# A change to a kernel

A Trainium2 kernel in Tile for eight cores. Each change is traced through the code before it is run; then its result is given, and at the end why.

## The inputs

From the reference program:

~~~python
kernel_name = 'mk_seq_postln_d1_jaxref_r8_57fcf7'
~~~

The reference program's inputs, by name, type and shape, before any split over the cores:

~~~text
L0_attn_x: bfloat16 [8, 1024, 128]
L0_attn_W_up: bfloat16 [128, 512]
L0_attn_conv_w: bfloat16 [4, 256]
L0_attn_conv_b: bfloat16 [256]
L0_attn_Wq: bfloat16 [64, 4, 4]
L0_attn_Wk: bfloat16 [64, 4, 4]
L0_attn_Wv: bfloat16 [64, 4, 4]
L0_attn_W_ig: bfloat16 [768, 4]
L0_attn_b_ig: bfloat16 [4]
L0_attn_W_fg: bfloat16 [768, 4]
L0_attn_b_fg: bfloat16 [4]
L0_attn_norm_w: bfloat16 [256]
L0_attn_skip: bfloat16 [256]
L0_attn_W_down: bfloat16 [256, 128]
L0_ffn_gate_w: bfloat16 [16, 128]
L0_ffn_ws_in: bfloat16 [128, 128]
L0_ffn_vs_in: bfloat16 [128, 128]
L0_ffn_ws_out: bfloat16 [128, 128]
L0_ffn_e_win: bfloat16 [16, 128, 64]
L0_ffn_e_vin: bfloat16 [16, 128, 64]
L0_ffn_e_wout: bfloat16 [16, 64, 128]
~~~

## The kernel

This version passes the check below.

~~~python
import contextlib
import numpy as np
import ml_dtypes
import concourse.bass as bass
import concourse.tile as tile
from concourse import mybir
BF = mybir.dt.bfloat16
F32 = mybir.dt.float32
ACT = mybir.ActivationFunctionType
ALU = mybir.AluOpType
AX = mybir.AxisListType
NEG = -1.0e30
def input_shard_spec():
    return {"L0_attn_x": (("core_a", "core_b", "hbm"), None, None)}
def _consts():
    p = np.arange(128)
    ident = np.eye(128)
    cmat = ident - (p[:, None] // 64 == p[None, :] // 64) / 64.0
    bdmask = (p[:, None] // 4 == np.arange(32)[None, :]).astype(np.float64)
    stack_i = (p[:, None] % 32 == np.arange(32)[None, :]).astype(np.float64)
    maskneg = np.where(p[:, None] > p[None, :], NEG, 0.0)
    cb = np.concatenate([ident, cmat, bdmask, stack_i, maskneg], axis=1)
    sel_g = np.zeros((128, 8, 128))
    for c in range(8):
        for m in range(2):
            for hh in range(2):
                sel_g[m * 64 + c * 4 + 2 * m + hh, c, hh * 64:hh * 64 + 64] = 1
    tri = (p[:, None] <= p[None, :]).astype(np.float64)
    z1 = np.zeros((128, 1))
    o1 = np.ones((128, 1))
    k32 = np.arange(32)
    headsel = np.zeros((128, 128))
    dmask = np.zeros((128, 16))
    headsel[:32] = (k32[:, None] % 2) == (p[None, :] // 64)
    dmask[:32] = (k32[:, None] // 2) == np.arange(16)[None, :]
    sel32 = np.zeros((128, 32))
    sel32[:32] = np.eye(32)
    nmid = -((p // 32) % 2 == 1).astype(np.float64)[:, None]
    cf = np.concatenate([ident, z1, -tri, o1, tri, headsel, dmask, sel32, nmid], axis=1)
    return cb.astype(ml_dtypes.bfloat16), cf.astype(np.float32), sel_g.reshape(128, -1).astype(ml_dtypes.bfloat16)
def kernel(tc, ins, outs):
    nc = tc.nc
    PE, V, S, G, SP = nc.tensor, nc.vector, nc.scalar, nc.gpsimd, nc.sync
    out = outs[0][:]
    I = {k[3:]: v[:] for k, v in ins.items()}
    cb_np, cf_np, cs_np = _consts()
    cb_d = nc.inline_tensor(cb_np, name="cb_table")
    cf_d = nc.inline_tensor(cf_np, name="cf_table")
    cs_d = nc.inline_tensor(cs_np, name="cs_table")
    with contextlib.ExitStack() as st:
        cp = st.enter_context(tc.tile_pool(name="cp", bufs=1))
        wp = st.enter_context(tc.tile_pool(name="wp", bufs=3))
        fp = st.enter_context(tc.tile_pool(name="fp", bufs=7))
        pp = st.enter_context(tc.psum_pool(name="pp", bufs=3))
        dp = st.enter_context(tc.tile_pool(name="dp", bufs=1, space=bass.MemoryType.DRAM))
        st.enter_context(tc.manual_schedule(engines={mybir.EngineType.PE, mybir.EngineType.Activation, mybir.EngineType.Pool}))
        def bank(dtype=F32, tag="x"):
            return pp.tile([128, 512 if dtype == F32 else 1024], dtype, tag=tag, name=tag, bufs=6 if tag == "x" else 2)
        def ct(shape, dtype, name):
            return cp.tile(shape, dtype, name=name, tag=name)
        def mm(o, l, r, start=True, stop=True, grp=False):
            PE.matmul(o, l, r, start=start, stop=stop, skip_group_check=grp)
        x_sb = ct([128, 4, 2, 128], BF, "x_sb")
        xv = I["attn_x"][0].rearrange("(q p j) d -> p q j d", q=4, p=128, j=2)
        cb = ct([128, cb_np.shape[1]], BF, "cb")
        cf = ct([128, cf_np.shape[1]], F32, "cf")
        w_up = ct([128, 512], BF, "w_up")
        cs = ct([128, 8, 128], BF, "cs")
        cw = ct([128, 1024], BF, "cw")
        convb = ct([128, 2], BF, "convb")
        w3 = ct([128, 3, 2, 4], BF, "w3")
        wg = ct([128, 6, 8], BF, "wg")
        bg = ct([1, 8], BF, "bg")
        nw = ct([128, 2], BF, "nw")
        sk = ct([128, 2], BF, "sk")
        w_dn = ct([128, 2, 128], BF, "w_dn")
        gw = ct([16, 128], BF, "gw")
        win = ct([128, 18, 64], BF, "win")
        vin = ct([128, 18, 64], BF, "vin")
        wout = ct([128, 9, 128], BF, "wout")
        S.preload_act_table_set("silu_and_others")
        ones = ct([128, 512], BF, "ones")
        V.memset(cw[:], 0.0)
        V.memset(ones[:], 1.0)
        SP.dma_start(out=x_sb[:, 0:2], in_=xv[:, 0:2])
        S.dma_start(out=cw[0:1, :], in_=I["attn_conv_w"].flatten().unsqueeze(0))
        SP.dma_start(out=w_up[:], in_=I["attn_W_up"])
        S.dma_start(out=cb[:], in_=cb_d[:])
        SP.dma_start(out=x_sb[:, 2:4], in_=xv[:, 2:4])
        for i, n in enumerate(("attn_Wq", "attn_Wk", "attn_Wv")):
            (S, SP, S)[i].dma_start(out=w3[:, i], in_=I[n].rearrange("(m g) o d -> (g o) m d", m=2))
        SP.dma_start(out=wg[:, :, 0:4], in_=I["attn_W_ig"].rearrange("(k p) h -> p k h", p=128))
        SP.dma_start(out=wg[:, :, 4:8], in_=I["attn_W_fg"].rearrange("(k p) h -> p k h", p=128))
        xTp = ct([128, 3 + 1024], BF, "xTp")
        G.memset(xTp[:, 0:3], 0.0)
        G.dma_start(out=convb[:], in_=I["attn_conv_b"].rearrange("(m p) -> p m", m=2))
        G.dma_start(out=bg[:, 0:4], in_=I["attn_b_ig"].unsqueeze(0))
        G.dma_start(out=bg[:, 4:8], in_=I["attn_b_fg"].unsqueeze(0))
        SP.dma_start(out=cf[:], in_=cf_d[:])
        SP.dma_start(out=cs[:].rearrange("p c m -> p (c m)"), in_=cs_d[:])
        G.dma_start(out=nw[:], in_=I["attn_norm_w"].rearrange("(m p) -> p m", m=2))
        G.dma_start(out=sk[:], in_=I["attn_skip"].rearrange("(m p) -> p m", m=2))
        SP.dma_start(out=w_dn[:], in_=I["attn_W_down"].rearrange("(m p) d -> p m d", m=2))
        SP.dma_start(out=gw[:], in_=I["ffn_gate_w"])
        SP.dma_start(out=win[:, 16:18], in_=I["ffn_ws_in"].rearrange("d (e h) -> d e h", e=2))
        SP.dma_start(out=vin[:, 16:18], in_=I["ffn_vs_in"].rearrange("d (e h) -> d e h", e=2))
        SP.dma_start(out=wout[:, 8], in_=I["ffn_ws_out"])
        SP.dma_start(out=win[:, 0:16], in_=I["ffn_e_win"].rearrange("e d h -> d e h"))
        SP.dma_start(out=vin[:, 0:16], in_=I["ffn_e_vin"].rearrange("e d h -> d e h"))
        SP.dma_start(out=wout[:, 0:8], in_=I["ffn_e_wout"].rearrange("(j e) h d -> (e h) j d", e=2))
        ident, cmat = cb[:, 0:128], cb[:, 128:256]
        bdmask, stack_i, maskneg = cb[:, 256:288], cb[:, 288:320], cb[:, 320:448]
        eye0_f, ntri1_f, tri_f = cf[:, 0:129], cf[:, 129:258], cf[:, 258:386]
        identf = cf[:, 0:128]
        headsel_f, dmask_f = cf[0:32, 386:514], cf[0:32, 514:530]
        sel32_f, nmid = cf[:, 530:562], cf[:, 562:563]
        v_sb = ct([128, 8, 4, 65], BF, "v_sb")
        G.memset(v_sb[:, :, :, 64:65], 1.0)
        negc = ct([128, 128], F32, "negc")
        G.memset(negc[:], NEG)
        eps5 = ct([128, 1], F32, "eps5")
        G.memset(eps5[:], 1e-5)
        mhalf = ct([128, 8], F32, "mhalf")
        G.memset(mhalf[:], -0.5)
        rA = ct([1, 2, 4, 9], F32, "rA")
        G.memset(rA[:], NEG)
        one1 = ct([1, 1], F32, "one1")
        G.memset(one1[:], 1.0)
        t = bank(tag="op")
        for _ in range(6):
            mm(t[:], ones[:, 0:128], ones[:])
        wc = ct([128, 2, 4, 128], BF, "wc")
        tw = [bank(), bank()]
        for m in range(2):
            mm(tw[m][:].rearrange("p (k c) -> p k c", k=4), ones[:, 0:128], cw[:].rearrange("p (k m c) -> p m k c", k=4, m=2)[:, m])
        for m in range(2):
            V.tensor_tensor(wc[:, m], tw[m][:].rearrange("p (k c) -> p k c", k=4),
                            w_up[:, m * 128:(m + 1) * 128].unsqueeze(1).to_broadcast([128, 4, 128]), ALU.mult)
        def xtr(h):
            t = bank(BF)
            for q in range(2):
                for j in range(2):
                    PE.transpose(t[:, (q * 2 + j) * 128:(q * 2 + j + 1) * 128], x_sb[:, 2 * h + q, j, :], ident)
            S.copy(
                xTp[:, 3 + h * 512:3 + (h + 1) * 512].rearrange("d (q p j) -> d q p j", q=2, j=2),
                t[:, 0:512].rearrange("d (q j p) -> d q p j", q=2, j=2),
            )
        xT = xTp[:, 3:3 + 1024]
        szT = ct([128, 2, 1024], BF, "szT")
        xaT = ct([128, 2, 1024], BF, "xaT")
        bT = ct([128, 2, 1024], BF, "bT")
        def zproj(h):
            hs = slice(h * 512, (h + 1) * 512)
            for m in range(2):
                t = bank()
                mm(t[:], w_up[:, 256 + m * 128:256 + (m + 1) * 128], xT[:, hs])
                S.activation(szT[:, m, hs], t[:], ACT.Silu)
        def conv(h, m):
            t = bank()
            for i in range(4):
                mm(t[:], wc[:, m, i], xTp[:, h * 512 + i:h * 512 + i + 512], i == 0, i == 3)
            hs = slice(h * 512, (h + 1) * 512)
            S.activation(xaT[:, m, hs], t[:], ACT.Silu, bias=convb[:, m:m + 1])
        bd = ct([128, 6, 32, 4], BF, "bd")
        def BD(i, m):
            return bd[:, i * 2 + m].rearrange("p g d -> p (g d)")
        xtr(0)
        G.tensor_tensor(
            bd[:],
            w3[:].rearrange("p a m d -> p (a m) d").unsqueeze(2).to_broadcast([128, 6, 32, 4]),
            bdmask.unsqueeze(1).unsqueeze(3).to_broadcast([128, 6, 32, 4]),
            ALU.mult,
        )
        xtr(1)
        conv(0, 0)
        conv(0, 1)
        zproj(0)
        asb = ct([128, 2, 128], BF, "asb")
        mvt = ct([128, 2, 128], BF, "mvt")
        wgx = ct([128, 2, 8], BF, "wgx")
        wgv = ct([128, 2, 8], BF, "wgv")
        wupT = ct([128, 2, 128], BF, "wupT")
        wuv = ct([128, 264], BF, "wuv")
        tb = bank(BF)
        for m in range(2):
            PE.transpose(tb[:, m * 128:(m + 1) * 128], w_up[:, m * 128:(m + 1) * 128], ident)
        V.tensor_copy(wupT[:].rearrange("p m c -> p (m c)"), tb[:, 0:256])
        conv(1, 0)
        tf, tg = bank(), bank()
        for m in range(2):
            mm(tf[:, m * 128:(m + 1) * 128], BD(2, m), cmat)
            mm(tf[:, 256 + m * 128:256 + (m + 1) * 128], BD(0, m), BD(1, m))
        for m in range(2):
            mm(tg[:, 16 + m * 8:24 + m * 8], BD(2, m), wg[:, 4 + m, :])
        for m in range(2):
            mm(tg[:, m * 8:8 + m * 8], BD(0, m), wg[:, m, :], True, False)
            mm(tg[:, m * 8:8 + m * 8], BD(1, m), wg[:, 2 + m, :], False, True)
        V.tensor_copy(wgv[:].rearrange("p m c -> p (m c)"), tg[:, 16:32])
        V.tensor_copy(mvt[:].rearrange("p m c -> p (m c)"), tf[:, 0:256])
        V.tensor_copy(wgx[:].rearrange("p m c -> p (m c)"), tg[:, 0:16])
        V.tensor_scalar(asb[:].rearrange("p m c -> p (m c)"), tf[:, 256:512], 0.125, None, ALU.mult)
        zproj(1)
        conv(1, 1)
        t = bank()
        for m in range(2):
            mm(t[:, 256:264], wupT[:, m], wgv[:, m], m == 0, m == 1)
        for m in range(2):
            mm(t[:, m * 128:(m + 1) * 128], wupT[:, m], mvt[:, m])
        V.tensor_copy(wuv[:], t[:, 0:264])
        kt = ct([128, 8, 256], BF, "kt")
        def ktrans(cq):
            t = bank(BF)
            for ci in range(4):
                c = cq * 4 + ci
                for m in range(2):
                    PE.transpose(t[:, (ci * 2 + m) * 128:(ci * 2 + m + 1) * 128], xaT[:, m, c * 128:(c + 1) * 128], ident)
            V.tensor_copy(kt[:, 4 * cq:4 * cq + 4].rearrange("p c k -> p (c k)"), t[:, 0:1024])
        wds = ct([128, 2, 2, 128], BF, "wds")
        rx = ct([128, 144], BF, "rx")
        rw = ct([128, 4, 144], BF, "rw")
        sumg = ct([128, 16], F32, "sumg")
        wdT = ct([128, 4, 128], BF, "wdT")
        for a, wgt in ((0, nw), (1, sk)):
            for m in range(2):
                G.tensor_scalar(wds[:, a, m], w_dn[:, m], wgt[:, m:m + 1], None, ALU.mult)
        G.tensor_copy(rx[:, 0:128], ident)
        G.tensor_copy(rw[:, :, 0:128], wds[:].rearrange("p a m c -> p (a m) c"))
        def router_weights():
            tb = bank(BF)
            PE.transpose(tb[:, 512:528], gw[:], ident[0:16, 0:16])
            for a in range(2):
                for m in range(2):
                    k = (a * 2 + m) * 128
                    PE.transpose(tb[:, k:k + 128], wds[:, a, m], ident)
            V.tensor_scalar(rx[:, 128:144], tb[:, 512:528], -0.5, None, ALU.mult)
            V.tensor_copy(wdT[:].rearrange("p m c -> p (m c)"), tb[:, 0:512])
            t = bank()
            mm(t[:, 64:80], ones[:, 0:128], rx[:, 128:144])
            for k in range(4):
                mm(t[:, k * 16:(k + 1) * 16], wdT[:, k], rx[:, 128:144])
            V.tensor_copy(rw[:, :, 128:144], t[:, 0:64].rearrange("p (m e) -> p m e", m=4))
            V.tensor_copy(sumg[:], t[:, 64:80])
        ktrans(0)
        G.tensor_tensor(bT[:, 0], xaT[:, 0], szT[:, 0], ALU.mult)
        gp = bank()
        gpc = gp[:, 0:64].rearrange("p (t c h) -> p c t h", t=2, c=8)
        mm(gpc, ones[0:1, 0:128], bg[:].rearrange("o (t h) -> o t h", t=2).unsqueeze(1).to_broadcast([1, 8, 2, 4]), True, False, True)
        for c in range(8):
            mm(gpc[:, c], xT[:, c * 128:(c + 1) * 128], wuv[:, 256:264], False, False, True)
        for m in range(2):
            for c in range(8):
                mm(gpc[:, c], xaT[:, m, c * 128:(c + 1) * 128], wgx[:, m], False, m == 1 and c == 7, True)
        gv = gp[:, 0:64].rearrange("p (t k) -> p t k", t=2)
        S.preload_act_table_set("natural_log_exp_and_others")
        ig4 = ct([128, 4, 32], F32, "ig4")
        ex = ct([128, 32], F32, "ex")
        S.activation(ex[:], gv[:, 1], ACT.Abs)
        V.tensor_copy(ig4[:], gv[:, 0].unsqueeze(1).to_broadcast([128, 4, 32]))
        S.activation(ex[:], ex[:], ACT.Exp, scale=-1.0)
        S.activation(ex[:], ex[:], ACT.Ln, bias=1.0)
        lf4 = ct([128, 4, 32], F32, "lf4")
        V.scalar_tensor_tensor(
            lf4[:], gv[:, 1].unsqueeze(1).to_broadcast([128, 4, 32]), 0.0,
            ex[:].unsqueeze(1).to_broadcast([128, 4, 32]), ALU.min, ALU.subtract)
        lf4f = lf4[:].rearrange("p r k -> p (r k)")
        ig4f = ig4[:].rearrange("p r k -> p (r k)")
        qT = ct([128, 2, 1024], BF, "qT")
        def vproj(cp_):
            t = bank()
            for ci in range(2):
                c = cp_ * 2 + ci
                mm(t[:, ci * 256:(ci + 1) * 256], xT[:, c * 128:(c + 1) * 128], wuv[:, 0:256])
            S.copy(v_sb[:, 2 * cp_:2 * cp_ + 2, :, 0:64].rearrange("p c h d -> p (c h) d"),
                   t[:].rearrange("p (k d) -> p k d", d=64))
        def qproj(h, m):
            t = bank()
            hs = slice(h * 512, (h + 1) * 512)
            mm(t[:], asb[:, m], xaT[:, m, hs])
            S.copy(qT[:, m, hs], t[:])
        router_weights()
        qproj(0, 0)
        qproj(0, 1)
        alb = bank(tag="op")
        mm(alb[:, 0:129], ig4f, eye0_f, True, False)
        mm(alb[:, 0:129], lf4f, ntri1_f, False, True)
        alT = ct([128, 129], F32, "alT")
        V.tensor_copy(alT[:], alb[:, 0:129])
        cm = ct([128, 128], F32, "cm")
        V.tensor_tensor_scan(cm[:], alT[:, 0:128], negc[:], NEG, ALU.max, ALU.max)
        bb = bank(tag="op")
        mm(bb[:, 0:128], lf4f, tri_f)
        vproj(0)
        vproj(1)
        rp = bank()
        mm(rp[0:1, 32:64], alT[:, 128:129], sel32_f)
        mm(rp[0:1, 0:32], cm[:, 127:128], sel32_f)
        V.tensor_copy(
            rA[:, :, :, 1:9].rearrange("o t h c -> o t c h"),
            rp[0:1, 0:64].rearrange("o (t c h) -> o t c h", t=2, c=8),
        )
        prow = ct([1, 4, 9], F32, "prow")
        V.tensor_tensor_scan(
            prow[:].rearrange("o h c -> o (h c)"),
            rA[:, 0].rearrange("o h c -> o (h c)"),
            rA[:, 1].rearrange("o h c -> o (h c)"), NEG, ALU.max, ALU.add)
        prep = ct([1, 4, 8, 4], F32, "prep")
        V.tensor_copy(prep[:], prow[:, :, 0:8].rearrange("o h c -> o c h").unsqueeze(1).to_broadcast([1, 4, 8, 4]))
        qproj(1, 0)
        qproj(1, 1)
        rq = bank()
        mm(rq[:, 0:1], prep[:].rearrange("o r c h -> o (r c h)"), one1[:])
        pc = ct([128, 1], F32, "pc")
        V.tensor_copy(pc[:], rq[:, 0:1])
        nml = ct([128, 128], F32, "nml")
        V.tensor_scalar(nml[:], cm[:], pc[:, 0:1], -1.0, ALU.max, ALU.mult)
        mhi = ct([128, 128], BF, "mhi")
        V.tensor_copy(mhi[:], nml[:])
        mst = ct([128, 128], BF, "mst")
        V.scalar_tensor_tensor(mst[:], mhi[:], nmid, nml[:], ALU.mult, ALU.add)
        ec = ct([128, 2], F32, "ec")
        V.tensor_scalar(ec[:, 0:1], cm[:, 127:128], pc[:, 0:1], -1.0, ALU.max, ALU.mult)
        ahi = ct([128, 128], BF, "ahi")
        ast = ct([128, 128], BF, "ast")
        G.tensor_copy(ahi[:], alT[:, 0:128])
        amd = ct([128, 128], F32, "amd")
        G.tensor_scalar(amd[:], ahi[:], nmid, None, ALU.mult)
        G.tensor_tensor(ast[:], amd[:], alT[:, 0:128], ALU.add)
        md = ct([32, 128], F32, "md")
        V.tensor_tensor(md[:], nml[0:32], bb[0:32, 0:128], ALU.subtract)
        we = ct([32, 2, 128], F32, "we")
        S.activation(we[:, 0], alT[0:32, 0:128], ACT.Exp, bias=ec[0:32, 0:1])
        S.activation(ec[:, 1:2], pc[:], ACT.Exp, bias=ec[:, 0:1])
        S.activation(we[:, 1], md[:], ACT.Exp)
        dk = ct([32, 16], F32, "dk")
        V.tensor_scalar(dk[:], dmask_f, ec[0:32, 1:2], None, ALU.mult)
        D = ct([128, 4, 2, 512], BF, "D")
        dps = {}
        def decay_a(i):
            t = dps[i] = [bank(), bank()]
            for r in range(2):
                mm(t[r][:].rearrange("p (k s) -> p k s", s=128), ident,
                   maskneg.unsqueeze(1).to_broadcast([128, 4, 128]), True, False, True)
            for r in range(2):
                rows = slice(r * 64, r * 64 + 64)
                sel = stack_i[rows, i * 8:(i + 1) * 8].rearrange("p (k r) -> p k r", r=2)[:, :, r:r + 1]
                mm(t[r][:].rearrange("p (k s) -> p k s", s=128), ast[rows, :], sel.to_broadcast([64, 4, 128]), False, False, True)
        def decay_b(i):
            t = dps[i]
            for k in range(4):
                for r in range(2):
                    rows = slice(r * 64, r * 64 + 64)
                    kk = i * 8 + 2 * k + r
                    mm(t[r][:, k * 128:(k + 1) * 128], stack_i[rows, kk:kk + 1].to_broadcast([64, 128]), mst[rows, :], False, k == 3, True)
            for r in range(2):
                S.activation(D[:, i, r], t[r][:], ACT.Exp)
        P = ct([128, 4, 2, 2, 2, 128], BF, "P")
        def scores(i):
            t = [bank(), bank()]
            for ci in range(2):
                c = i * 2 + ci
                for hp in range(2):
                    for r in range(2):
                        rows = slice(r * 64, r * 64 + 64)
                        o = (ci * 2 + hp) * 128
                        mm(t[r][:, o:o + 128], xaT[rows, hp, c * 128:(c + 1) * 128], qT[rows, hp, c * 128:(c + 1) * 128])
            for r in range(2):
                V.tensor_tensor(P[:, i, r].rearrange("p c h s -> p (c h s)"), t[r][:], D[:, i, r], ALU.mult)
        qs = ct([128, 2, 1024], BF, "qs")
        gst = ct([128, 128], BF, "gst")
        def inter_scale(h):
            t = [bank(), bank()]
            for ci in range(4):
                for m in range(2):
                    rows = slice(m * 64, m * 64 + 64)
                    mm(t[m][:, ci * 128:(ci + 1) * 128], cs[rows, h * 4 + ci], gst[rows, :])
            for m in range(2):
                if h == 0:
                    V.tensor_tensor(qs[:, m, h * 512:(h + 1) * 512], qT[:, m, h * 512:(h + 1) * 512], t[m][:], ALU.mult)
                else:
                    gb = wp.tile([128, 512], BF, name="gb")
                    S.copy(gb[:], t[m][:])
                    G.tensor_tensor(qs[:, m, h * 512:(h + 1) * 512], qT[:, m, h * 512:(h + 1) * 512], gb[:], ALU.mult)
        decay_a(0)
        decay_b(0)
        S.activation(gst[:], nml[:], ACT.Exp, bias=pc[:, 0:1])
        wt = bank()
        for i in range(2):
            PE.transpose(wt[:, i * 32:(i + 1) * 32], we[:, i], identf[0:32, 0:32])
        mm(wt[:, 64:80], headsel_f, dk[:])
        wte = ct([128, 80], F32, "wte")
        V.tensor_copy(wte[:], wt[:, 0:80])
        V.tensor_scalar(wte[:, 32:64], wte[:, 32:64], 1.0e12, None, ALU.min)
        w_tok, emd_tok, dec = wte[:, 0:32], wte[:, 32:64], wte[:, 64:80]
        wv = ct([128, 7, 4, 65], BF, "wv")
        def wvmul(e, c0, c1):
            e.tensor_tensor(wv[:, c0:c1].rearrange("p c h d -> p (c h) d"), v_sb[:, c0:c1].rearrange("p c h d -> p (c h) d"),
                            w_tok[:, c0 * 4:c1 * 4].unsqueeze(2).to_broadcast([128, (c1 - c0) * 4, 65]), ALU.mult)
        wvmul(G, 0, 1)
        wvmul(G, 1, 3)
        s_sb = ct([128, 7, 2, 65], BF, "s_sb")
        def state(c0, c1):
            t = bank(tag="op")
            for c in range(c0, c1):
                o = (c - c0) * 130
                for m in range(2):
                    for r in range(2):
                        mm(t[r * 64:r * 64 + 64, o + m * 65:o + m * 65 + 65], kt[:, c, (2 * m + r) * 64:(2 * m + r + 1) * 64], wv[:, c, 2 * m + r])
            n = c1 - c0
            if c0 >= 4:
                ub = wp.tile([128, 3, 2, 65], F32, name="ub")
                S.copy(ub[:, 0:n].rearrange("p c m d -> p (c m d)"), t[:, 0:n * 130])
                for c in range(c0, c1):
                    sd = wp.tile([128, 2, 65], F32, name="sd")
                    G.tensor_tensor(sd[:], s_sb[:, c - 1], dec[:, c * 2:c * 2 + 2].unsqueeze(2).to_broadcast([128, 2, 65]), ALU.mult)
                    G.tensor_tensor(s_sb[:, c], sd[:], ub[:, c - c0], ALU.add)
                return
            for c in range(c0, c1):
                o = (c - c0) * 130
                for m in range(2):
                    src = t[:, o + m * 65:o + m * 65 + 65]
                    if c == 0:
                        V.tensor_copy(s_sb[:, c, m], src)
                    else:
                        V.scalar_tensor_tensor(s_sb[:, c, m], s_sb[:, c - 1, m], dec[:, c * 2 + m:c * 2 + m + 1], src, ALU.mult, ALU.add)
        hA = ct([128, 2, 1024], BF, "hA")
        x1T = ct([128, 8, 128], BF, "x1T")
        cT_d = dp.tile([16, 1024], BF, name="cT_d")
        cbs = ct([128, 8, 1024], BF, "cbs")
        stt = {}
        def numer(i):
            t = [bank(), bank()]
            for ci in range(2):
                c = i * 2 + ci
                for hp in range(2):
                    for r in range(2):
                        rows = slice(r * 64, r * 64 + 64)
                        if c > 0:
                            o = (ci * 2 + hp) * 65
                            mm(t[r][:, o:o + 65], qs[rows, hp, c * 128:(c + 1) * 128], s_sb[rows, c - 1, hp],
                               c == max(1, 2 * i) and hp == 0, False, True)
            sq = wp.tile([128, 2, 4, 64], F32, name="sq")
            wn = wp.tile([128, 2, 4], F32, name="wn")
            em = emd_tok[:, i * 8:(i + 1) * 8].rearrange("p (c m r) -> p r c m", c=2, m=2)
            nvs = []
            for r in range(2):
                for ci in range(2):
                    c = i * 2 + ci
                    for hp in range(2):
                        o = (ci * 2 + hp) * 65
                        mm(t[r][:, o:o + 65], P[:, i, r, ci, hp], v_sb[:, c, 2 * hp + r], False, ci == 1 and hp == 1, True)
                nv = t[r][:, 0:260].rearrange("p (k d) -> p k d", d=65)
                nvs.append(nv)
                S.activation(sq[:, r], nv[:, :, 0:64], ACT.Square)
                qn = nv[:, :, 64].rearrange("p (c m) -> p c m", c=2)
                wr = wn[:, r].rearrange("p (c m) -> p c m", c=2)
                V.scalar_tensor_tensor(wr, qn, -1.0, em[:, r], ALU.mult, ALU.max)
                V.tensor_tensor(wr, qn, wr, ALU.max)
            ss = wp.tile([128, 8], F32, name="ss")
            V.tensor_reduce(ss[:], sq[:].rearrange("p c h d -> p (c h) d"), AX.X, ALU.add)
            w1 = wp.tile([128, 8], F32, name="w1")
            V.tensor_scalar(w1[:], wn[:].rearrange("p r k -> p (r k)"), 1e-6, 1e-3, ALU.add, ALU.mult)
            V.tensor_tensor(w1[:], w1[:], w1[:], ALU.mult)
            V.scalar_tensor_tensor(w1[:], ss[:], 1.0 / 64, w1[:], ALU.mult, ALU.add)
            stt[i] = (w1, nvs)
        def numer_b(i, pool=False):
            w1, nvs = stt[i]
            rs = wp.tile([128, 2, 4, 1], F32, name="rs")
            rsf = rs[:].rearrange("p r k o -> p (r k o)")
            if pool:
                G.tensor_tensor(rsf, w1[:], mhalf[:], ALU.pow)
            else:
                S.activation(rsf, w1[:], ACT.Ln)
                S.activation(rsf, rsf, ACT.Exp, scale=-0.5)
            hn = wp.tile([128, 2, 2, 2, 64], BF, name="hn")
            V.tensor_tensor(hn[:, :, :, 0].rearrange("p c m d -> p (c m) d"), nvs[0][:, :, 0:64], rs[:, 0].to_broadcast([128, 4, 64]), ALU.mult)
            V.tensor_tensor(hn[:, 1, :, 1], nvs[1][:, 2:4, 0:64], rs[:, 1, 2:4].to_broadcast([128, 2, 64]), ALU.mult)
            for k in range(2):
                S.activation(hn[:, k // 2, k % 2, 1], nvs[1][:, k, 0:64], ACT.Copy, scale=rs[:, 1, k])
            stt[i] = hn
        def gate_out(i):
            hn = stt[i]
            t = bank(BF)
            for m in range(2):
                for ci in range(2):
                    PE.transpose(t[:, (m * 2 + ci) * 128:(m * 2 + ci + 1) * 128], hn[:, ci, m].rearrange("p r d -> p (r d)"), ident)
            tok = slice(i * 256, (i + 1) * 256)
            V.tensor_tensor(hA[:, :, tok], t[:, 0:512].rearrange("p (m s) -> p m s", m=2), szT[:, :, tok], ALU.mult)
        yps = {}
        def yproj_a(i):
            yp = yps[i] = bank(tag="op")
            for j in range(2):
                sl = slice(i * 256 + j, (i + 1) * 256, 2)
                o = yp[:, j * 144:(j + 1) * 144]
                mm(o, xT[:, sl], rx[:], j == 0, False, True)
                for m in range(2):
                    mm(o, bT[:, m, sl], rw[:, 2 + m], False, False, True)
        def yproj(i):
            yp = yps[i]
            for j in range(2):
                sl = slice(i * 256 + j, (i + 1) * 256, 2)
                o = yp[:, j * 144:(j + 1) * 144]
                for m in range(2):
                    mm(o, hA[:, m, sl], rw[:, m], False, m == 1 and j == 1, True)
            st6 = wp.tile([128, 2, 6], F32, name="st6")
            mv = wp.tile([128, 2, 2], F32, name="mv")
            rstd = wp.tile([128, 2], F32, name="rstd")
            nb = wp.tile([128, 2], F32, name="nb")
            x1 = wp.tile([128, 2, 128], BF, name="x1")
            for j in range(2):
                V.bn_stats(st6[:, j], yp[:, j * 144:j * 144 + 128])
                V.bn_aggr(mv[:, j], st6[:, j])
            stt[i] = (yp, mv, rstd, nb, x1)
        def ln1(i):
            yp, mv, rstd, nb, x1 = stt[i]
            G.tensor_scalar(rstd[:], mv[:, :, 1], 1e-5, None, ALU.add)
            G.tensor_tensor(rstd[:], rstd[:], mhalf[:, 0:2], ALU.pow)
            g = wp.tile([128, 2, 16], F32, name="g")
            for j in range(2):
                V.scalar_tensor_tensor(g[:, j], sumg[:], mv[:, j, 0:1], yp[:, j * 144 + 128:(j + 1) * 144], ALU.mult, ALU.subtract)
            V.scalar_tensor_tensor(nb[:], mv[:, :, 0], -1.0, rstd[:], ALU.mult, ALU.mult)
            for j in range(2):
                S.activation(g[:, j], g[:, j], ACT.Tanh, scale=rstd[:, j:j + 1])
            for j in range(2):
                S.activation(x1[:, j], yp[:, j * 144:j * 144 + 128], ACT.Identity, bias=nb[:, j:j + 1], scale=rstd[:, j:j + 1])
            stt[i] = (x1, g)
        def router(i):
            x1, g = stt[i]
            top = wp.tile([128, 2, 8], F32, name="top")
            cu = wp.tile([128, 2, 16], F32, name="cu")
            sm = wp.tile([128, 2], F32, name="sm")
            comb = wp.tile([128, 2, 16], BF, name="comb")
            V.tensor_scalar(g[:], g[:], 1.0, 1e-30, ALU.add, ALU.max)
            for j in range(2):
                V.max(top[:, j], g[:, j])
                V.scalar_tensor_tensor(cu[:, j], g[:, j], top[:, j, 3:4], g[:, j], ALU.is_ge, ALU.mult, accum_out=sm[:, j:j + 1])
            V.reciprocal(sm[:], sm[:])
            V.tensor_tensor(comb[:], cu[:], sm[:].unsqueeze(2).to_broadcast([128, 2, 16]), ALU.mult)
            stt[i] = (x1, comb)
        def x1_out(i):
            x1 = stt[i][0]
            t = bank(BF)
            for j in range(2):
                PE.transpose(t[:, j * 128:(j + 1) * 128], x1[:, j], ident)
            S.copy(x1T[:, 2 * i:2 * i + 2].rearrange("d t p -> d (t p)"), t[:, 0:256])
        def comb_out(i):
            x1, comb = stt[i]
            t = bank(BF)
            for j in range(2):
                PE.transpose(t[0:16, j * 128:(j + 1) * 128], comb[:, j], ident)
            cT = wp.tile([16, 256], BF, name="cT")
            S.copy(cT[:], t[0:16, 0:256])
            tok = slice(i * 256, (i + 1) * 256)
            SP.dma_start(out=cT_d[:, tok], in_=cT[:])
            for hh in range(2):
                SP.dma_start(out=cbs[hh * 64:(hh + 1) * 64, :, tok],
                             in_=cT_d[:, tok].rearrange("(j e) t -> e j t", e=2)[hh].partition_broadcast(64))
        scores(0)
        decay_a(1)
        decay_b(1)
        inter_scale(0)
        scores(1)
        state(0, 1)
        ktrans(1)
        vproj(2)
        vproj(3)
        wvmul(G, 3, 5)
        numer(0)
        wvmul(G, 5, 7)
        G.tensor_tensor(bT[:, 1], xaT[:, 1], szT[:, 1], ALU.mult)
        state(1, 4)
        decay_a(2)
        decay_b(2)
        decay_a(3)
        decay_b(3)
        inter_scale(1)
        numer_b(0)
        scores(2)
        numer(1)
        state(4, 7)
        yproj_a(0)
        gate_out(0)
        yproj(0)
        numer_b(1)
        S.preload_act_table_set("silu_and_others")
        scores(3)
        numer(2)
        ln1(0)
        yproj_a(1)
        gate_out(1)
        router(0)
        yproj(1)
        x1_out(0)
        numer_b(2, True)
        comb_out(0)
        numer(3)
        ln1(1)
        yproj_a(2)
        gate_out(2)
        router(1)
        yproj(2)
        x1_out(1)
        numer_b(3, True)
        comb_out(1)
        every = ct([128, 8, 1024], BF, "every")
        ov = out.rearrange("b (q p j) d -> p b q (j d)", q=4, j=2)
        order = [8, 0, 1, 2, 3, 4, 5, 6, 7]
        ops, us = {}, {}
        def ffn_second(h, i):
            j = order[i]
            for tt in range(4):
                mm(ops[h][:, tt * 128:(tt + 1) * 128], us[h, i][:, tt * 128:(tt + 1) * 128], wout[:, j], False, i == 8 and tt == 3, True)
        def ffn_step(h, i, lag=4, pool=()):
            j = order[i]
            xh = x1T[:, 4 * h:4 * h + 4].rearrange("d t p -> d (t p)")
            if i == 0:
                ops[h] = bank(tag="op")
                for tt in range(4):
                    mm(ops[h][:, tt * 128:(tt + 1) * 128], x1T[:, 4 * h + tt], ident, tt == 0, False, True)
            hp, vp = bank()[:], bank()[:]
            mm(hp, win[:, 2 * j:2 * j + 2].rearrange("d e h -> d (e h)"), xh)
            mm(vp, vin[:, 2 * j:2 * j + 2].rearrange("d e h -> d (e h)"), xh)
            s = fp.tile([128, 512], BF, name="s")
            u = fp.tile([128, 512], BF, name="u")
            S.activation(s[:], hp, ACT.Silu)
            V.tensor_tensor(u[:], s[:], vp, ALU.mult)
            if j < 8:
                u2 = fp.tile([128, 512], BF, name="u2")
                (G if i in pool else V).tensor_tensor(u2[:], u[:], cbs[:, j, h * 512:(h + 1) * 512], ALU.mult)
                u = u2
            us[h, i] = u
            if i >= lag:
                ffn_second(h, i - lag)
        def ffn_end(h, lag, fast):
            for k in range(9 - lag, 9):
                ffn_second(h, k)
            op = ops[h]
            mv = wp.tile([128, 4, 2], F32, name="mvb")
            rstd = wp.tile([128, 4], F32, name="rstdb")
            fin = wp.tile([128, 512], BF, name="fin")
            for q in range(2):
                st6 = wp.tile([128, 2, 6], F32, name="st6b")
                qs_ = slice(2 * q, 2 * q + 2)
                for tt in range(2):
                    V.bn_stats(st6[:, tt], op[:, (q * 2 + tt) * 128:(q * 2 + tt + 1) * 128])
                    V.bn_aggr(mv[:, 2 * q + tt], st6[:, tt])
                if fast:
                    if q == 0:
                        S.preload_act_table_set("natural_log_exp_and_others")
                    S.activation(rstd[:, qs_], mv[:, qs_, 1], ACT.Ln, bias=eps5[:, 0:1])
                    S.activation(rstd[:, qs_], rstd[:, qs_], ACT.Exp, scale=-0.5)
                else:
                    G.tensor_scalar(rstd[:, qs_], mv[:, qs_, 1], 1e-5, None, ALU.add)
                    G.tensor_tensor(rstd[:, qs_], rstd[:, qs_], mhalf[:, 0:2], ALU.pow)
            for tt in range(4):
                V.tensor_scalar(fin[:, tt * 128:(tt + 1) * 128], op[:, tt * 128:(tt + 1) * 128], mv[:, tt, 0:1], rstd[:, tt:tt + 1], ALU.subtract, ALU.mult)
            for q in range(2):
                qq = 2 * h + q
                ev = every[:, :, qq * 256:(qq + 1) * 256]
                inc = cc.remote_dma_broadcast_einops(ev, fin[:, q * 256:(q + 1) * 256], remote_sem=cc.sems[qq], repeat="R p f -> S p R f")
                cc.wait_inc(cc.sems[qq], inc, acquire=[ev])
                SP.dma_start(out=ov[:, :, qq], in_=ev)
        with tc.collective(replica_groups=[list(range(8))], shared_outs=[every[:]], sems=4) as cc:
            ffn_step(0, 0)
            ffn_step(0, 1)
            yproj_a(3)
            gate_out(3)
            ln1(2)
            ffn_step(0, 2)
            yproj(3)
            x1_out(2)
            router(2)
            ffn_step(0, 3)
            ln1(3)
            comb_out(2)
            ffn_step(0, 4)
            x1_out(3)
            router(3)
            ffn_step(0, 5)
            ffn_step(0, 6, pool=(6,))
            comb_out(3)
            ffn_step(0, 7)
            ffn_step(0, 8)
            ffn_step(1, 0)
            ffn_step(1, 1, pool=(1,))
            ffn_end(0, 4, False)
            for i in range(2, 9):
                ffn_step(1, i, pool=(2, 4, 6))
            ffn_end(1, 4, True)
~~~

## The check

Each version is built for the chip and then run in the instruction-level simulator with its race detector on. The run must end, and the outputs must be finite and agree with the reference within bounds. A version can fail by a data race, a semaphore race, a deadlock, NaN or inf, wrong values, a read of memory that it has not written, or a refusal by the build. The simulator fills memory that was never written with NaN and refuses most reads of bytes that still belong to an earlier tile. Tile gives a tile its slot at its first write; tiles of one tag take their slots in the order in which the code first writes them, while other ready work may be reordered; a deadlock over slots is found when the kernel is built.

## Change 1, to the kernel above

~~~diff
--- before.py
+++ after.py
@@ -462,15 +462,12 @@
             V.tensor_tensor(w1[:], w1[:], w1[:], ALU.mult)
             V.scalar_tensor_tensor(w1[:], ss[:], 1.0 / 64, w1[:], ALU.mult, ALU.add)
             stt[i] = (w1, nvs)
-        def numer_b(i, pool=False):
+        def numer_b(i):
             w1, nvs = stt[i]
             rs = wp.tile([128, 2, 4, 1], F32, name="rs")
             rsf = rs[:].rearrange("p r k o -> p (r k o)")
-            if pool:
-                G.tensor_tensor(rsf, w1[:], mhalf[:], ALU.pow)
-            else:
-                S.activation(rsf, w1[:], ACT.Ln)
-                S.activation(rsf, rsf, ACT.Exp, scale=-0.5)
+            S.activation(rsf, w1[:], ACT.Ln)
+            S.activation(rsf, rsf, ACT.Exp, scale=-0.5)
             hn = wp.tile([128, 2, 2, 2, 64], BF, name="hn")
             V.tensor_tensor(hn[:, :, :, 0].rearrange("p c m d -> p (c m) d"), nvs[0][:, :, 0:64], rs[:, 0].to_broadcast([128, 4, 64]), ALU.mult)
             V.tensor_tensor(hn[:, 1, :, 1], nvs[1][:, 2:4, 0:64], rs[:, 1, 2:4].to_broadcast([128, 2, 64]), ALU.mult)
@@ -510,26 +507,38 @@
                 V.bn_stats(st6[:, j], yp[:, j * 144:j * 144 + 128])
                 V.bn_aggr(mv[:, j], st6[:, j])
             stt[i] = (yp, mv, rstd, nb, x1)
-        def ln1(i):
+        def ln1(i, tanh=False):
             yp, mv, rstd, nb, x1 = stt[i]
-            G.tensor_scalar(rstd[:], mv[:, :, 1], 1e-5, None, ALU.add)
-            G.tensor_tensor(rstd[:], rstd[:], mhalf[:, 0:2], ALU.pow)
+            if tanh:
+                G.tensor_scalar(rstd[:], mv[:, :, 1], 1e-5, None, ALU.add)
+                G.tensor_tensor(rstd[:], rstd[:], mhalf[:, 0:2], ALU.pow)
+            else:
+                S.activation(rstd[:], mv[:, :, 1], ACT.Ln, bias=eps5[:, 0:1])
+                S.activation(rstd[:], rstd[:], ACT.Exp, scale=-0.5)
+            V.scalar_tensor_tensor(nb[:], mv[:, :, 0], -1.0, rstd[:], ALU.mult, ALU.mult)
+            for j in range(2):
+                S.activation(x1[:, j], yp[:, j * 144:j * 144 + 128], ACT.Identity, bias=nb[:, j:j + 1], scale=rstd[:, j:j + 1])
             g = wp.tile([128, 2, 16], F32, name="g")
             for j in range(2):
                 V.scalar_tensor_tensor(g[:, j], sumg[:], mv[:, j, 0:1], yp[:, j * 144 + 128:(j + 1) * 144], ALU.mult, ALU.subtract)
-            V.scalar_tensor_tensor(nb[:], mv[:, :, 0], -1.0, rstd[:], ALU.mult, ALU.mult)
-            for j in range(2):
-                S.activation(g[:, j], g[:, j], ACT.Tanh, scale=rstd[:, j:j + 1])
-            for j in range(2):
-                S.activation(x1[:, j], yp[:, j * 144:j * 144 + 128], ACT.Identity, bias=nb[:, j:j + 1], scale=rstd[:, j:j + 1])
-            stt[i] = (x1, g)
-        def router(i):
-            x1, g = stt[i]
+            if not tanh:
+                rm = wp.tile([128, 2], F32, name="rm")
+                V.tensor_scalar(rm[:], rstd[:], -2.0, None, ALU.mult)
+                rstd = rm
+            stt[i] = (x1, g, rstd)
+        def router(i, tanh=False):
+            x1, g, rstd = stt[i]
+            for j in range(2):
+                S.activation(g[:, j], g[:, j], ACT.Tanh if tanh else ACT.Exp, scale=rstd[:, j:j + 1])
+            if tanh:
+                V.tensor_scalar(g[:], g[:], 1.0, 1e-30, ALU.add, ALU.max)
+            else:
+                V.tensor_scalar(g[:], g[:], 1.0, None, ALU.add)
+                V.reciprocal(g[:], g[:])
             top = wp.tile([128, 2, 8], F32, name="top")
             cu = wp.tile([128, 2, 16], F32, name="cu")
             sm = wp.tile([128, 2], F32, name="sm")
             comb = wp.tile([128, 2, 16], BF, name="comb")
-            V.tensor_scalar(g[:], g[:], 1.0, 1e-30, ALU.add, ALU.max)
             for j in range(2):
                 V.max(top[:, j], g[:, j])
                 V.scalar_tensor_tensor(cu[:, j], g[:, j], top[:, j, 3:4], g[:, j], ALU.is_ge, ALU.mult, accum_out=sm[:, j:j + 1])
@@ -581,26 +590,25 @@
         gate_out(0)
         yproj(0)
         numer_b(1)
-        S.preload_act_table_set("silu_and_others")
         scores(3)
         numer(2)
+        yproj_a(1)
         ln1(0)
-        yproj_a(1)
         gate_out(1)
-        router(0)
+        numer(3)
+        numer_b(2)
         yproj(1)
         x1_out(0)
-        numer_b(2, True)
-        comb_out(0)
-        numer(3)
-        ln1(1)
+        router(0)
         yproj_a(2)
         gate_out(2)
+        ln1(1)
+        numer_b(3)
+        yproj(2)
         router(1)
-        yproj(2)
+        S.preload_act_table_set("silu_and_others")
         x1_out(1)
-        numer_b(3, True)
-        comb_out(1)
+        comb_out(0)
         every = ct([128, 8, 1024], BF, "every")
         ov = out.rearrange("b (q p j) d -> p b q (j d)", q=4, j=2)
         order = [8, 0, 1, 2, 3, 4, 5, 6, 7]
@@ -660,24 +668,25 @@
                 cc.wait_inc(cc.sems[qq], inc, acquire=[ev])
                 SP.dma_start(out=ov[:, :, qq], in_=ev)
         with tc.collective(replica_groups=[list(range(8))], shared_outs=[every[:]], sems=4) as cc:
-            ffn_step(0, 0)
-            ffn_step(0, 1)
             yproj_a(3)
             gate_out(3)
-            ln1(2)
+            ffn_step(0, 0)
+            ln1(2, True)
+            yproj(3)
+            comb_out(1)
+            ffn_step(0, 1)
+            x1_out(2)
+            router(2, True)
             ffn_step(0, 2)
-            yproj(3)
-            x1_out(2)
-            router(2)
+            ln1(3, True)
             ffn_step(0, 3)
-            ln1(3)
+            x1_out(3)
+            router(3, True)
             comb_out(2)
             ffn_step(0, 4)
-            x1_out(3)
-            router(3)
             ffn_step(0, 5)
+            comb_out(3)
             ffn_step(0, 6, pool=(6,))
-            comb_out(3)
             ffn_step(0, 7)
             ffn_step(0, 8)
             ffn_step(1, 0)
~~~

### Trace

1. The diff, hunk by hunk.
   - `numer_b` loses its `pool` branch. `rs` is now always made by two ScalarE activations (`Ln`, `Exp`) on `w1`.
   - `ln1` gains `tanh=False`. Its default makes `rstd` on ScalarE with `eps5`. `x1` is now written before `g`, a new tag `rm` in `wp` (bufs=3) holds -2·rstd, and `stt[i]` becomes a triple.
   - `router` takes over the activation on `g`, with either `Tanh` or `Exp` plus reciprocal.
   - The middle sequence is reordered: `numer(3)` before `numer_b(2)`, `yproj_a(1)` before `ln1(0)`, `comb_out(0)` last, and the table preload later.
   - In the collective block `yproj_a(3)` and `gate_out(3)` move before `ffn_step(0, 0)`, and `ln1(2, True)` moves after it. `comb_out(1)` moves here. This touches the `x` and `op` PSUM tags.

2. Operands of the new `numer_b` and `ln1`. `S.activation(rstd[:], mv[:, :, 1], ACT.Ln, bias=eps5[:, 0:1])` reads SBUF and writes a [128, 2] tile. `eps5` is set by `G.memset(eps5[:], 1e-5)` near the top. The Trainium skill's ScalarE page gives func(scale·in+bias), so Ln(var+1e-5), then Exp with scale -0.5, is the same reciprocal root as the pow. The `else` path for `numer_b` is the one already used for i=0 and 1. This closes.

3. Does the router's new arithmetic agree? `rx[:, 128:144]` carries gate weights times -0.5, and `g` = sumg·mean − y, which is half the centred logit. The old value is tanh(g·r)+1 = 2·sigmoid(2gr). The new one is 1/(1+exp(−2gr)) = sigmoid(2gr), since `rm` = −2·rstd. The factor 2 leaves the top-4 threshold alone and cancels in the division by `sm`. An overflowing exponential would need a very large logit; the drawn float32 inputs give no sign of one. This closes.

4. Triples and pairs in `stt`. `ln1(0)` stores (x1, g, rstd), `x1_out(0)` takes element 0, `router(0)` unpacks three and stores (x1, comb), and `comb_out(0)` unpacks two. For i=1: `ln1(1)`, `router(1)`, `x1_out(1)`, `comb_out(1)`. For i=2: `ln1(2, True)`, `x1_out(2)`, `router(2, True)`, `comb_out(2)`. The last trip, i=3, has the same order. No unpacking mismatches.

5. Does `numer(3)` before `numer_b(2)` exhaust the six `x` banks? First writes in order: n1a, n1b, go0, s3a, s3b, n2a, then n2b (takes n1a, read out by `numer_b(1)`), go1 (n1b), n3a (go0, read by the `hA` product), n3b (s3a, read by `scores(3)`'s product), xo0 (s3b). Next go2 takes n2a, released by `numer_b(2)`, which is written earlier. Then xo1 takes n2b, co0 takes go1, and go3 takes n3a, released by `numer_b(3)`, also earlier. Every release is issued ahead of the write that needs it. `w1` has three slots; `w1(3)` follows `w1(0)`, which `numer_b(0)` finished with. This tag closes.

6. The other PSUM tag: `bufs=6 if tag == "x" else 2`, so `op` has two slots. Its tiles in the middle are state(0,1), state(1,4), state(4,7), yp0, yp1, yp2. yp1 reuses the bank of state(4,7) or the one before it, whose readers come earlier. yp2 needs yp0 freed; its last readers are in `ln1(0)` (bn_stats, the `g` subtract, the `Identity` into `x1`), written before `yproj_a(2)`. This closes.

7. The `op` tiles in the collective block. New first-write order: yp3 (`yproj_a(3)`), then ops[0] (`ffn_step(0, 0)`). yp3 takes yp1's slot, since `ln1(1)` is written earlier. At that point yp2 and yp3 hold both slots. Who frees yp2? `yproj(2)` stores `yp` in `stt[2]`, and the last readers are in `ln1(2, True)`: the subtract into `g` and `S.activation(x1[:, j], yp[:, j * 144:j * 144 + 128], ACT.Identity, ...)`. yp3 is freed later still, by `ln1(3, True)`. Both calls come after `ffn_step(0, 0)`.

8. Does something let ops[0] wait without harm? In `ffn_step(0, 0)` the first TensorE work is `mm(ops[h][:, ...], x1T[:, 4 * h + tt], ident, ...)`, and only afterwards `mm(hp, ...)` and `mm(vp, ...)`. ScalarE then does `S.activation(s[:], hp, ACT.Silu)`. The code sets `tc.manual_schedule(engines={... PE, ... Activation, ... Pool})`, so TensorE and ScalarE keep the written order. The chain:
   - the ops[0] matmul waits for a slot, that is for ScalarE's `Identity` reads of yp2;
   - that `Identity` stands behind the `Silu` of `ffn_step(0, 0)` on ScalarE;
   - that `Silu` waits for the `hp` matmul;
   - the `hp` matmul stands behind the ops[0] matmul on TensorE.

   The chain returns to its start.

9. Could the old order show the same knot? There ops[0] was written before yp3, so it took yp1's slot, freed by the earlier `ln1(1)`. yp3 then waited for yp2, freed by `ln1(2)`. No ScalarE work stood between `yproj_a(3)` and `ln1(2)`: `gate_out(3)` uses only TensorE and VectorE. The old order has no cycle, so the move itself makes one. Nor can VectorE's free ordering help, because every link lies on TensorE or ScalarE.

10. Remaining places, briefly. `comb_out(1)` writes `cbs` columns 256–511 after `router(1)` and before the first j<8 step, `ffn_step(0, 1)`, reads columns 0–511. `comb_out(0)` precedes it too. `x1T` chunks 0–3 come from `x1_out(0)` and `x1_out(1)`, both ahead. `comb_out(3)` comes before `ffn_step(1, 1)`. All close.

11. Weighing. The arithmetic, the unpacking and the `x` banks hold. The two `op` slots are both occupied when ops[0] is first written, and the release depends on ScalarE work queued behind a consumer of later TensorE work. That cycle does not depend on timing, so the forecast is that the build finds a deadlock over slots before any value is computed.

Verdict before the run: it deadlocks (chance of passing: 4 in 100).

### Result

The version deadlocked.

~~~text
concourse.bass_interp.DeadlockException: Deadlock detected!
Tile op_954 (needed by I-955, InstMatmult from kernel.py::62) is waiting for a slot of tag 'op' (without tag= or offset=, a tile's tag is its name) of pool 'pp' (bufs=2); all of that tag's slots are held by op_866, op_941.
If the tiles on a line above must be live at the same time, raise bufs= for their tag or give some of them another tag.
Core 0, ins I-956, InstMatmult from kernel.py::62 deadlocked waiting for instruction I-955, InstMatmult from kernel.py::62 to start in instruction I-956
Core 0, ins I-957, InstMatmult from kernel.py::62 deadlocked waiting for instruction I-955, InstMatmult from kernel.py::62 to start in instruction I-957
Core 0, ins I-965, InstActivation from kernel.py::632 deadlocked waiting for instruction I-961, InstMatmult from kernel.py::62 to complete in instruction I-965
Core 0, ins I-966, InstTensorTensor from kernel.py::633 deadlocked waiting for instruction I-965, InstActivation from kernels/tile_own_70c2
~~~

## Trying a fix

Steps 7 and 8 found it: `op_954`, needed by I-955, is `ops[0]`; holders `op_866` and `op_941` are yp2 and yp3. I-965 is the `Silu` waiting for I-961. `ln1(2, True)` must precede `ffn_step(0, 0)`; this keeps `yproj_a(3)` and `gate_out(3)` first.

~~~diff
--- before.py
+++ after.py
@@ -671,6 +671,6 @@
             yproj_a(3)
             gate_out(3)
+            ln1(2, True)
             ffn_step(0, 0)
-            ln1(2, True)
             yproj(3)
             comb_out(1)
~~~

The `Identity` reads of yp2 now precede the first `Silu` on ScalarE and need only `yproj(2)`, Pool and VectorE work, so `ops[0]` gets that slot. yp3 is released by `ln1(3, True)`, ahead of `ops[1]` in `ffn_step(1, 0)`. No tag gains a tile. The remaining risk is a fault hidden behind the deadlock, such as the router's exponential form or an `x` bank; the counts in the trace speak against it. Chance of passing: 90 in 100.

The patched version passed the check.

The run confirms that the swap is enough: the build ends and the values agree with the reference, though the patched version was not run on a chip. The patch cures the fault. It gives up the placing of `ffn_step(0, 0)` ahead of the `ln1` call for i=2, which the kernel before the change had too, so the first `Silu` no longer precedes those `Identity` activations on ScalarE. Another place to mend was `ffn_step(0, 0)` ahead of `yproj_a(3)`, which no run tested; the try's "must precede" holds only while `yproj_a(3)` stays first and the rest of the code, `ffn_step` included, stays as it is.

## Why change 1 failed

The rule that decides the case comes from the code: the `op` tag has two slots, and `manual_schedule` keeps TensorE and ScalarE in written order. A slot must therefore be released by work that does not stand behind the work asking for it.

Before the change, `ffn_step(0, 0)` asked for its `op` tile ahead of `yproj_a(3)`, when `ln1(1)` had already released yp1's slot.

On a chip. The build stops while the instructions are being ordered, so no program exists and nothing reaches a chip.

The trace in hindsight. Steps 7 and 8 decided it. The message prints the wait for the slot and the wait of the `Silu` for its matmul; that the `Identity` stands behind the `Silu`, and that matmul behind the blocked one, is read from the code.

One detail of step 1 is false: `ln1(2)` already stood after `ffn_step(0, 0)` before the change, and the diff moves it ahead of `ffn_step(0, 1)`. The later steps do not rest on that detail.

One detail of step 6 is false: `bn_stats` reads yp0 in `yproj(0)`, not in `ln1(0)`. The call is earlier still, and the `g` subtract and the `Identity` in `ln1(0)` remain the last readers, so the step's conclusion holds.

The failing run did not test the arithmetic of steps 2 and 3, since the build stopped first. The patched version carries those same lines and passed. Step 3's remark that the inputs give "no sign" of an overflowing exponential was a guess. The pass shows that the outputs for the check's inputs are finite and within bounds.

To carry over. When a reordering moves the first write of a tile whose tag has few slots, list the holders at that point and check that at least one holder's last reader does not stand, on an engine kept in written order, behind the new tile's first write or behind work that waits for that write.
